# A change to a kernel

A Trainium2 kernel in raw Bass. Each change is traced through the code before it is run; then its result is given, and at the end why.

## The inputs

From the reference program:

~~~python
kernel_name = 'mk_decoder_postln_d1_seqx_r8_5c6ec9'
~~~

The reference program's inputs, by name, type and shape:

~~~text
x: float32 [16, 64, 256]
ctx_1024: float32 [16, 64, 128]
L0_attn_Wq: float32 [256, 256]
L0_attn_Wk: float32 [256, 256]
L0_attn_Wv: float32 [256, 256]
L0_attn_Wo: float32 [256, 256]
L0_attn_Wbeta: float32 [256, 16]
L0_attn_ln_w: float32 [16, 16]
L0_attn_ln_b: float32 [16, 16]
L0_attn_Wg1: float32 [256, 16]
L0_attn_Wg2: float32 [16, 256]
L0_attn_norm_w: float32 [256]
L0_xattn_Wq: float32 [256, 2048]
L0_xattn_Wk: float32 [128, 2048]
L0_xattn_Wv: float32 [128, 2048]
L0_xattn_Wo: float32 [2048, 256]
L0_xattn_gq: float32 [128]
L0_xattn_gk: float32 [128]
L0_ffn_w_gate_up: float32 [1408, 256]
L0_ffn_w_down: float32 [256, 704]
~~~

## The kernel

This version passes the check below. Parts that the changes do not touch are left out, as marked.

~~~python
from contextlib import ExitStack
import concourse.bass as bass
from concourse import mybir
F32 = mybir.dt.float32
BF16 = mybir.dt.bfloat16
ALU = mybir.AluOpType
ACT = mybir.ActivationFunctionType
AX = mybir.AxisListType
P = 128
B, T, D = 16, 64, 256
H, DH, C = 16, 16, 16
NCH = T // C
KT = D // P
XH, XD, CD = 16, 128, 128
FF = 704
NT = B * T // P
CW = KT * B * C
G = KT * B
# ... lines 19 to 22 left out
ROUND = 12582912.0
TTT_EPS, RMS_EPS, LN_EPS, Q_EPS = 1e-6, 1e-5, 1e-5, 1e-8
# ... lines 25 to 31 stand in the diff
    with stack:
        slab_words = 53200
        stack.enter_context(nc.sbuf_tensor("slab", [P, slab_words], F32))
        base = nc.sbuf_base - slab_words * 4
        cursor = [0]
        at_of = {}
        def place(name, words, dtype=F32, parts=P, over=None):
            n = words if dtype == F32 else words * 2
            if over:
                at_of[name] = at_of[over]
                return nc.alloc_sbuf_tensor_at(name, [parts, n], dtype, offset=base + at_of[over] * 4)
            at_of[name] = cursor[0]
            t = nc.alloc_sbuf_tensor_at(name, [parts, n], dtype, offset=base + cursor[0] * 4)
            cursor[0] += (words + 7) // 8 * 8
            assert cursor[0] <= slab_words, (name, cursor[0])
            return t
# ... lines 48 to 51 left out
        tri = place("tri", C)
        eps_t = place("eps_t", 8)
        mhalf = place("mhalf", 16)
# ... lines 55 to 61 stand in the diff
        s2 = place("s2", D)
        wo = place("wo", KT * D)
        ogt = place("ogt", KT * B * T)
        kt_at = cursor[0]
        kt = place("kt", XH * B * T)
        after_kt = cursor[0]
        cursor[0] = kt_at
# ... lines 69 to 73 left out
        assert cursor[0] <= kt_at + 6 * XH * P
        cursor[0] = kt_at + 6 * XH * P
# ... lines 76 to 81 stand in the diff
        ak = place("ak", G * (C + 32), over="ctx2")
        ttt_at = cursor[0]
        kq = place("kq", NCH * G * 2 * C)
# ... lines 85 to 91 stand in the diff
        qbR = place("qbR", NCH * CW)
        sgR = place("sgR", NCH * CW)
        negeta = place("negeta", NCH * G)
# ... lines 95 to 109 left out
        prelim_end = cursor[0]
        cursor[0] = chain_at
# ... lines 112 to 119 left out
        m12 = place("m12", 2 * G)
        m1, m2 = m12[:, 0:G], m12[:, G:2 * G]
# ... lines 122 to 127 stand in the diff
        winv = place("winv", 16)
        ksq = place("ksq", 2 * BANK)
        cursor[0] = at_of["wR"]
        rr = place("rr", D)
        assert cursor[0] <= chain_at
        cursor[0] = chain_at
        qt = place("qt", XH * P)
        pr = place("pr", 2 * XH * T)
# ... lines 136 to 140 left out
        xq = place("xq", D // 2, BF16)
        xqt = place("xqt", KT * P // 2, BF16)
        hqt = place("hqt", NK2 * P // 2, BF16)
        rkb = place("rkb", 2 * XH * T)
        pt, x2, st6, mv, rstd, am, inv, sx, sh, qf, yd, x3 = late.values()
        cursor[0] = at_of["kq"] + NT * D
        x1t = place("x1t", 2 * KT * P)
# ... lines 148 to 154 stand in the diff
        for n, at in enumerate((at_of["pR"], at_of["qbR"], at_of["sgR"], at_of["pR"] + KT * BANK)):
            cursor[0] = at
            xwq.append(place("xwq%d" % n, KT * BANK))
        cursor[0] = at_of["qbR"] + KT * BANK
        us = place("us", FF)
        assert cursor[0] <= at_of["sgR"]
# ... lines 161 to 166 stand in the diff
        def bank(n, w=BANK, at=0):
# ... lines 168 to 173 stand in the diff
                sems[name] = stack.enter_context(nc.semaphore(name))
            return sems[name]
        def groups(ap, w):
            return ap.rearrange("p (g w) -> p g w", w=w)
        def spread(ap, n, w):
            return ap.rearrange("p (g o) -> p g o", o=1).broadcast_to([P, n, w])
# ... lines 180 to 193 left out
        for kind, by in (("k", "dve"), ("q", "act"), ("v", "dve")):
# ... lines 195 to 197 left out
        for half in range(2):
# ... lines 199 to 216 left out
        def emptied_by(n):
            by = jobs[n][2]
            return sem("prep_" + by), sum(1 for j in jobs[:n + 1] if j[2] == by)
# ... lines 220 to 233 stand in the diff
            by = turns[at][3]
            return sem("turn_" + by), sum(1 for t in turns[:at + 1] if t[3] == by)
# ... lines 236 to 247 stand in the diff
            def load(dst, src, name):
                sp.dma_start(dst, src).then_inc(sem("ld_" + name), 16)
# ... lines 250 to 258 left out
            for t, v in ((wR, ln_w.rearrange("h e -> (h e)")), (bR, ln_b.rearrange("h e -> (h e)"))):
                for j in range(4):
# ... lines 261 to 268 stand in the diff
            load(gks[:, 0:1], gk.rearrange("(p o) -> p o", o=1), "gain")
# ... lines 270 to 273 left out
            def roots_to_rows(half):
                sp.wait_ge(sem("k_rooted"), half + 1)
                krow = (krow0, krow1)[half]
                for odd in range(2):
                    at = 64 * half + 32 * odd
                    sp.dma_start(kroot[half].rearrange("b (r o) t -> o r b t", o=2)[odd],
                                 krow[at:at + XH // 2, :].rearrange("p (b t) -> p b t", t=T)).then_inc(sem("k_rows_out"), 16)
                sp.wait_ge(sem("k_rows_out"), 32 * (half + 1))
                sp.dma_start(kinv[:, half * T:(half + 1) * T], kroot[half].rearrange("b h t -> (b h) t")).then_inc(sem("k_roots_in"), 16)
            def scales_out(half):
                sp.wait_ge(sem("k_inverted"), half + 1)
                sp.dma_start(kscale[half * B // 2:(half + 1) * B // 2, :].rearrange("b (h t) -> (b h) t", t=T),
                             kinv[:, half * T:(half + 1) * T]).then_inc(sem("k_scales_out"), 16)
            def scale_rows(i):
                sp.wait_ge(sem("k_scales_out"), 16 * (i // 4 + 1))
                if i >= 2:
                    sp.wait_ge(sem("s_read"), i - 1)
                for b2 in range(2):
                    sp.dma_start(rkb[b2 * T:(b2 + 1) * T, (i % 2) * XH * T:(i % 2 + 1) * XH * T],
                                 kscale[2 * i + b2:2 * i + b2 + 1, :].broadcast_to([T, XH * T])).then_inc(sem("ld_rkb%d" % (i % 2)), 16)
# ... lines 294 to 316 stand in the diff
                    t = i - 3
                    sp.wait_ge(sem("x3_ready"), t + 1)
# ... lines 319 to 324 stand in the diff
        def _(pe):
            mm = nc.tensor.matmul
            def wait(pair):
                pe.wait_ge(*pair)
            def open_job(kind, *key):
                n = index_of[(kind, key)]
                if n >= 8:
                    wait(emptied_by(n - 8))
# ... lines 333 to 365 left out
            for hh in range(KT):
# ... lines 367 to 373 stand in the diff
                    b = n * 8 + t
                    last = nc.tensor.transpose(bank(bk, T, t * T), ctx2[0:T, b * CD:(b + 1) * CD], ident[0:T, 0:T])
# ... lines 376 to 390 left out
            for n in range(4):
# ... lines 392 to 394 left out
                lo, hi = (0, 6) if part == 0 else (6, NW1)
# ... lines 396 to 421 left out
            def key_sum(n):
                half, h = n // XH, n % XH
                rows = slice(64 * half + 32 * (h % 2), 64 * half + 32 * (h % 2) + 32)
                pe.wait_ge(sem("k_squared"), n + 1)
# ... lines 426 to 443 stand in the diff
                        yield g, j, slice(32 * j, 32 * j + 32)
# ... lines 445 to 471 left out
            wait(emptied_by(max(n for n in range(len(jobs)) if n % 8 == 4)))
            scores_ttt(0, 0)
# ... lines 474 to 501 stand in the diff
                    wait(turn_emptied(*turns[at - 2][:3]))
                return 6 + at % 2
            def turn_done(ins):
                ins.then_inc(sem("turn_done"), 1)
            def q_quarter(i, qn):
                n = 4 * i + qn
                if qn == 0:
                    pe.wait_ge(sem("tp_evac"), tp_of[("x1t", i, 0)] + 1)
# ... lines 510 to 520 left out
                    pe.wait_ge(sem("tp_evac"), n - 1)
                return 2 + n % 2
            def q_transpose(i, n):
                pe.wait_ge(sem("q_evac"), 4 * i + n + 1)
                bk = open_tp("qt", i, n)
                for t in range(4):
                    last = nc.tensor.transpose(bank(bk, P, t * P), qtok[:, (n % 2) * BANK + t * P:(n % 2) * BANK + (t + 1) * P], ident[:, :])
                last.then_inc(sem("tp_done"), 1)
            def p_transpose(i):
                pe.wait_ge(sem("p_ready"), i + 1)
                for n in range(2):
                    bk = open_tp("pt", i, n)
                    for t in range(4):
                        col = (i % 2) * XH * T + (n * 4 + t) * P
                        last = nc.tensor.transpose(bank(bk, P, t * P), pr[:, col:col + P], ident[:, :])
                    last.then_inc(sem("tp_done"), 1)
            def scores(i):
                pe.wait_ge(sem("tp_evac"), tp_of[("qt", i, 3)] + 1)
                if i >= 1:
                    pe.wait_ge(sem("s_read"), i)
                for h in range(XH):
                    for b2 in range(2):
                        last = mm(ps[b2 * T:(b2 + 1) * T, 4 * BANK + h * T:4 * BANK + (h + 1) * T],
# ... lines 544 to 569 stand in the diff
                o = bank(bk).bitcast(BF16)
                for k in range(KT):
                    last = nc.tensor.transpose(o[:, k * P:(k + 1) * P], xq[:, k * P:(k + 1) * P], ident_b[:, :])
                last.then_inc(sem("tp_done"), 1)
            def gate_up(i, pieces):
                pe.wait_ge(sem("tp_evac"), tp_of[("xqt", i, 0)] + 1)
# ... lines 576 to 583 left out
                pe.wait_ge(sem("hq_ready"), i + 1)
# ... lines 585 to 589 left out
                last.then_inc(sem("tp_done"), 1)
            def ffn_down(i):
                pe.wait_ge(sem("tp_evac"), tp_of[("hqt", i, 0)] + 1)
# ... lines 593 to 597 left out
            def ttt_out(i):
                bk = open_turn("wo", i)
                for k in range(KT):
                    last = mm(bank(bk, D), ogt[:, k * B * T + i * P:k * B * T + (i + 1) * P], wo[:, k * D:(k + 1) * D],
                              start=k == 0, stop=k == KT - 1)
                turn_done(last)
            def x1_transpose(i):
                pe.wait_ge(sem("x1_ready"), i + 1)
                bk = open_tp("x1t", i, 0)
                for k in range(KT):
                    last = nc.tensor.transpose(bank(bk, P, k * P), xn[:, i * D + k * P:i * D + (k + 1) * P], ident[:, :])
                last.then_inc(sem("tp_done"), 1)
# ... lines 610 to 615 stand in the diff
                    q_quarter(i, 0)
                if last3:
# ... lines 618 to 660 stand in the diff
            act.wait_ge(sem("wg2_zero"), 1)
# ... lines 662 to 709 left out
            for n in range(4):
                bk = job_at("w1t", n)
                k, part = n // 2, n % 2
                lo, hi = (0, 6) if part == 0 else (6, NW1)
# ... lines 714 to 737 left out
            for k in range(KT):
                A(wo[:, k * D:(k + 1) * D], wo[:, k * D:(k + 1) * D], ACT.Copy, scale=nwc[:, k:k + 1]).then_inc(sem("wo_scaled"), 1)
            A(gks[:, 1:2], gks[:, 0:1], ACT.Copy, scale=gqs[:, 0:1]).then_inc(sem("gains"), 1)
            act.wait_ge(sem("gains"), 1)
            act.wait_ge(sem("consts"), 2)
            def key_roots(half):
                act.wait_ge(sem("k_summed"), (half + 1) * XH)
# ... lines 745 to 763 stand in the diff
            def state_root(c, h):
                own = slice(h * B, (h + 1) * B)
                root_of(vs[:, own], sdc[:, own], "vs_ready", 2 * (c - 1) + h + 1, "sd_ready")
            def output_square(c):
                act.wait_ge(sem("qh_read"), 2 * c + 2)
                A(osq[:, :], qhR[:, :], ACT.Square).then_inc(sem("o_squared"), 1)
            def gated_square(c):
                act.wait_ge(sem("og_ready"), c + 1)
# ... lines 772 to 805 stand in the diff
                return 6 + at % 2
            def freed(ins):
                ins.then_inc(sem("turn_act"), 1)
            def q_quarter(i, qn):
# ... lines 810 to 813 left out
                if n >= 2:
                    j, m = (i, qn - 2) if qn >= 2 else (i - 1, qn + 2)
                    act.wait_ge(sem("tp_done"), tp_of[("qt", j, m)] + 1)
                if qn == 0 and i >= 1:
                    act.wait_ge(sem("rq_ready"), i)
# ... lines 819 to 822 left out
            def tp_out(kind, i, n=0):
                at = tp_of[(kind, i, n)]
                src = bank(2 + at % 2)
                act.wait_ge(sem("tp_done"), at + 1)
# ... lines 827 to 838 left out
                else:
                    if i >= 2:
# ... lines 841 to 858 stand in the diff
                        .then_inc(sem("sg_ready"), 1)
            for i, cur, prev, last2, last3, nxt, nxt2 in pipeline():
                if cur:
# ... lines 862 to 897 stand in the diff
            steps = [0]
            def step(ins):
                steps[0] += 1
                ins.then_inc(sem("dve_step"), 1)
                dve.wait_ge(sem("dve_step"), steps[0])
# ... lines 903 to 1067 left out
            for c in range(NCH):
# ... lines 1069 to 1077 left out
                    output_sums(2 * c - 1)
                    output_inverse(2 * c - 1)
# ... lines 1080 to 1086 stand in the diff
                    output_sums(2 * c)
                after_own_terms(c, 1)
# ... lines 1089 to 1104 left out
            def turn(kind, i, n=0):
                at = turn_of[(kind, i, n)]
                dve.wait_ge(sem("turn_done"), at + 1)
                return 6 + at % 2
            def freed(ins, kind, i, n=0):
                ins.then_inc(sem("turn_dve"), 1)
                dve.wait_ge(*turn_emptied(kind, i, n))
            norms = [0]
            def norm_stats(src):
                step(V.bn_stats(st6[:, 0:6], src))
                V.bn_aggr(mv[:, 0:2], st6[:, 0:6]).then_inc(sem("var_ready"), 1)
                norms[0] += 1
            def norm_apply(dst, src):
                dve.wait_ge(sem("rstd_ready"), norms[0])
                return V.tensor_scalar(dst, src, mv[:, 0:1], rstd[:, 0:1], ALU.subtract, ALU.mult)
            def quantise(dst, src, scale_to):
                step(V.tensor_reduce(am[:, 0:1], src, AX.X, ALU.max, apply_absolute_value=True))
                step(V.tensor_scalar(scale_to, am[:, 0:1], 1.0 / 127.0, Q_EPS, ALU.mult, ALU.max))
                step(V.reciprocal(inv[:, 0:1], scale_to))
                step(V.tensor_scalar(dst[0], src, inv[:, 0:1], ROUND, ALU.mult, ALU.add))
# ... lines 1125 to 1134 stand in the diff
                dve.wait_ge(sem("x3_ready"), t + 1)
            dve.wait_ge(sem("ld_x"), 64)
            for i, cur, prev, last2, last3, nxt, nxt2 in pipeline():
# ... lines 1138 to 1171 stand in the diff
                    dve.wait_ge(sem("s_read"), i + 1)
                    step(V.tensor_reduce(mx[:, :], groups(z, T), AX.X, ALU.max))
                    V.tensor_tensor(groups(z, T), groups(z, T), spread(mx[:, :], XH, T), ALU.subtract).then_inc(sem("s_shifted"), 1)
                    if i == 0:
# ... lines 1176 to 1202 stand in the diff
            steps = [0]
            def step(ins):
                steps[0] += 1
                ins.then_inc(sem("pool_step"), 1)
                pool.wait_ge(sem("pool_step"), steps[0])
            GP.memset(wg2[:, :], 0.0).then_inc(sem("wg2_zero"), 1)
# ... lines 1209 to 1272 left out
            GP.tensor_tensor(qbR[:, own], qbR[:, own], sgR[:, own], ALU.mult).then_inc(sem("out_terms"), 1)
            pool.wait_ge(sem("out_terms"), 1)
            GP.tensor_tensor(chunk4(sgR[:, own]), chunk4(sgR[:, own]), per_feature(wR[:, :]), ALU.mult).then_inc(sem("out_terms"), 1)
# ... lines 1276 to 1279 left out
            def inverse_root():
                norms[0] += 1
                pool.wait_ge(sem("var_ready"), norms[0])
                step(GP.tensor_scalar(rstd[:, 1:2], mv[:, 1:2], LN_EPS, None, ALU.add))
# ... lines 1284 to 1306 stand in the diff
_OUTS = [((B, T, D), 'float32')]
def kernel(**inputs):
# ... lines 1309 to 1314 left out
    for name in _INS:
        a = _np.ascontiguousarray(inputs[name])
        arrays[f"in_{name}_dram"] = a
        args.append(nc.dram_tensor(f"in_{name}_dram", a.shape, _mybir.dt.from_np(a.dtype), kind="ExternalInput").ap())
    for i, (shape, dtype) in enumerate(_OUTS):
        dt = _mybir.dt.from_np(_np.dtype(dtype))
        args.append(nc.dram_tensor(f"out_{i}_dram", shape, dt, kind="ExternalOutput").ap())
# ... lines 1322 to 1325 left out
~~~

## The check

Each version is built for the chip and then run in the instruction-level simulator with its race detector on. The run must end, and the outputs must be finite and agree with the reference within bounds. A version can fail by a data race, a semaphore race, a deadlock, NaN or inf, wrong values, a read of memory that it has not written, or a refusal by the build. The simulator fills memory that was never written with NaN and refuses most reads of bytes that still belong to an earlier tile.

## Change 1, to the kernel above

~~~diff
--- before.py
+++ after.py
@@ -25,7 +25,15 @@
 BANK = 512
 GW = 2 * C + 32
 NKU = 2 * XH
-KEY_PLACES = [(2, 1, 2, 2, 1), (1, 2, 1, 1, 2, 1), (1, 2, 1, 1, 2, 1), (1, 2, 3, 2)]
+NVU = 4 * B
+NLATE = 20
+NVS = NVU - NLATE
+FILLS = ([u for n in range(XH) for u in (("key", n), ("row", n))]
+         + [u for n in range(12) for u in (("key", XH + n), ("row", XH + 2 * n), ("row", XH + 2 * n + 1))]
+         + [("row", n) for n in range(XH + 24, NVS)] + [("key", n) for n in range(NKU - 4, NKU)])
+FILL_PLACES = [(0, 2, 1, 2, 2, 1, 1), (1, 3, 2, 2, 5, 2, 1), (1, 3, 2, 2, 5, 2, 1), (1, 5, 0, 4, 5, 2, 18)]
+LATE_PLACES = {-2: 4, -1: 4, 0: 12}
+assert len(FILLS) == sum(map(sum, FILL_PLACES)) and sum(LATE_PLACES.values()) == NLATE
 def decoder_block(nc, x, ctx_in, Wq, Wk, Wv, Wo, Wbeta, ln_w, ln_b, Wg1, Wg2, norm_w,
                   XWq, XWk, XWv, XWo, gq, gk, w1_in, w2_in, out):
     stack = ExitStack()
@@ -55,7 +63,9 @@
         gqs = place("gqs", 8)
         gks = place("gks", 8)
         ctx2 = place("ctx2", B * CD)
+        rvb0 = place("rvb0", XH // 2 * D, over="ctx2")
         mvo = place("mvo", XH * D)
+        rva = place("rva", XH * D, over="mvo")
         w1t = place("w1t", KT * FF, BF16)
         w2t = place("w2t", NK2 * D // 2, BF16)
         s1 = place("s1", 2 * FF)
@@ -76,6 +86,13 @@
         xt = place("xt", KT * B * T)
         xwvt = place("xwvt", XH * CD)
         assert cursor[0] <= after_kt
+        vst = []
+        for n in range(3):
+            cursor[0] = kt_at + ((4 + n) * XH + 12) * P
+            vst.append(place("vst%d" % n, BANK))
+        cursor[0] = at_of["ctx2"] + G * (C + 32)
+        vst.append(place("vst3", BANK))
+        assert cursor[0] <= at_of["mvo"]
         cursor[0] = after_kt - BANK
         krow0 = place("krow0", BANK)
         assert cursor[0] == after_kt
@@ -85,7 +102,6 @@
         xn = place("xn", NT * D, over="kq")
         xwk = place("xwk", XH * XD)
         ctxt = place("ctxt", B * T)
-        krow1 = place("krow1", BANK, over="ctxt")
         pR = place("pR", NCH * CW)
         onehot = place("onehot", 64)
         kinv = place("kinv", P)
@@ -122,6 +138,8 @@
         vs, sdc, rs, rn = (place(n, G) for n in ("vs", "sdc", "rs", "rn"))
         qhR, osq, oR = (place(n, CW) for n in ("qhR", "osq", "oR"))
         ovs, osd, ors = (place(n, G) for n in ("ovs", "osd", "ors"))
+        krow1 = place("krow1", BANK)
+        assert cursor[0] <= prelim_end
         cursor[0] = max(cursor[0], prelim_end)
         kb = place("kb", 2 * CW)
         wsc = place("wsc", 16)
@@ -148,7 +166,7 @@
         qtok = place("qtok", 2 * BANK)
         qjunk = place("qjunk", BANK)
         assert cursor[0] <= at_of["xwk"]
-        cxp = place("cxp", XH * P)
+        rvb1 = place("rvb1", XH // 2 * D)
         gs = place("gs", FF)
         assert cursor[0] <= at_of["pR"]
         xwq = []
@@ -161,6 +179,8 @@
         cursor[0] = at_of["sgR"] + KT * BANK
         sg = place("sg", FF)
         hq = place("hq", FF // 2, BF16)
+        late_st = [us[:, 0:BANK], sg[:, 0:BANK], pr[:, XH * T:XH * T + BANK], pr[:, XH * T + BANK:2 * XH * T]]
+        rows_of = [(rvb0[:, :], rvb1[:, :]), (rva[:, 0:XH // 2 * D], rva[:, XH // 2 * D:XH * D])]
         qraw_ss, rq, mx, sm, rsm = (place(n, XH) for n in ("qss", "rq", "mx", "sm", "rsm"))
         assert cursor[0] <= at_of["wR"]
         ps = stack.enter_context(nc.psum_tensor("ps", [P, 8 * BANK], F32))
@@ -168,6 +188,7 @@
             return ps[:, n * BANK + at:n * BANK + at + w]
         kroot = nc.dram_tensor("kroot", [2, B // 2, XH, T], F32).ap()
         kscale = nc.dram_tensor("kscale", [B, XH * T], F32).ap()
+        vrow = nc.dram_tensor("vrow", [B, P, XH // 2 * D], F32).ap()
         sems = {}
         def sem(name):
             if name not in sems:
@@ -220,14 +241,16 @@
         def pipeline():
             for i in range(-2, NT + 3):
                 yield i, 0 <= i < NT, 0 <= i - 1 < NT, 0 <= i - 2 < NT, 0 <= i - 3 < NT, 0 <= i + 1 < NT, 0 <= i + 2 < NT
+        def late_rows(i):
+            before = sum(n for j, n in LATE_PLACES.items() if j < i)
+            return range(before, before + LATE_PLACES.get(i, 0))
         turns = []
         for i, cur, prev, last2, last3, nxt, nxt2 in pipeline():
             turns += [("down", i - 3, 0, "dve")] * last3
-            turns += [("cp", i - 1, n, "act") for n in range(2)] * prev
+            turns += [("gu", i - 2, n, "dve") for n in range(4)] * last2
             turns += [("wo", i + 2, 0, "dve")] * nxt2
-            turns += [("cp", i - 1, n, "act") for n in range(2, 4)] * prev
-            turns += [("gu", i - 2, n, "dve") for n in range(4)] * last2
             turns += [("y", i - 1, 0, "dve")] * prev
+            turns += [("row", n, 0, "act") for n in late_rows(i)]
         turn_of = {t[:3]: n for n, t in enumerate(turns)}
         def turn_emptied(kind, i, n=0):
             at = turn_of[(kind, i, n)]
@@ -236,12 +259,19 @@
         tps = []
         for i, cur, prev, last2, last3, nxt, nxt2 in pipeline():
             tps += [("hqt", i - 3, 0)] * last3
+            tps += [("xqt", i - 2, 0)] * last2
+            tps += [("qt", i, 0), ("qt", i, 1), ("qt", i, 2)] * cur
             tps += [("pt", i - 1, 0), ("pt", i - 1, 1)] * prev
-            tps += [("qt", i, 0), ("qt", i, 1), ("qt", i, 2)] * cur
-            tps += [("xqt", i - 2, 0)] * last2
             tps += [("qt", i, 3)] * cur
             tps += [("x1t", i + 1, 0)] * nxt
         tp_of = {t: n for n, t in enumerate(tps)}
+        def fill_emptied(f):
+            kind, n = FILLS[f]
+            return sem("key_emptied" if kind == "key" else "row_staged"), n + 1
+        def rows_stored(n):
+            return sem("rows_stored%d" % (n % 4)), 16 * (n // 4 + 1)
+        def late_stored(n):
+            return sem("late_stored%d" % (n % 4)), 16 * (n // 4 + 1)
         block = stack.enter_context(nc.Block())
         @block.sync
         def _(sp):
@@ -261,8 +291,7 @@
                     src = v.rearrange("(o a j w) -> o j a w", o=1, j=4, w=32)[:, j]
                     load(t[32 * j:32 * j + 32, :].rearrange("p (a w) -> p a w", w=32), src.broadcast_to([32, KT, 32]), "vec")
             load(w2n[:, :].rearrange("p (k n) -> p k n", n=FF), w2_in.rearrange("(k p) n -> p k n", p=P), "w2")
-            for half in range(2):
-                load(ctx2[half * T:(half + 1) * T, :].rearrange("p (b c) -> p b c", c=CD), ctx_in.rearrange("b s c -> s b c"), "ctx")
+            load(ctx2[0:T, :].rearrange("p (b c) -> p b c", c=CD), ctx_in.rearrange("b s c -> s b c"), "ctx")
             load(xwv[:, :], XWv, "xwv")
             load(xwo[:, :].rearrange("p (h n) -> p h n", n=D), XWo.rearrange("(h p) n -> p h n", p=XD), "xwo")
             load(xwk[:, :], XWk, "xwk")
@@ -294,23 +323,56 @@
             def load_xwq(qn):
                 load(xwq[qn][:, :].rearrange("p (k n) -> p k n", k=KT),
                      XWq[:, qn * BANK:(qn + 1) * BANK].rearrange("(k p) n -> p k n", p=P), "xwq%d" % qn)
-            roots_to_rows(0)
+            def store_rows(lo, hi):
+                for n in range(lo, hi):
+                    sp.wait_ge(sem("row_staged"), n + 1)
+                    b, m = n // 4, n % 4
+                    sp.dma_start(vrow[b, :, m * BANK:(m + 1) * BANK], vst[n % 4][:, :]).then_inc(sem("rows_stored%d" % (n % 4)), 16)
+            def store_late(n):
+                sp.wait_ge(*turn_emptied("row", n))
+                b, m = (NVS + n) // 4, (NVS + n) % 4
+                sp.dma_start(vrow[b, :, m * BANK:(m + 1) * BANK], late_st[n % 4]).then_inc(sem("late_stored%d" % (n % 4)), 16)
+            def load_rows(t, b2):
+                b = 2 * t + b2
+                for n in range(4 * b, 4 * b + 4):
+                    if n < NVS:
+                        sp.wait_ge(*rows_stored(n))
+                    else:
+                        sp.wait_ge(*late_stored(n - NVS))
+                if t >= 2:
+                    sp.wait_ge(sem("turn_done"), turn_of[("y", t - 2, 0)] + 1)
+                sp.dma_start(rows_of[t % 2][b2], vrow[b]).then_inc(sem("ld_rows%d" % (t % 2)), 16)
+            store_rows(0, 13)
             sp.wait_ge(sem("mg_done"), 2 * 2)
             load_xwq(0)
             load_x()
-            scales_out(0)
+            store_rows(13, 17)
+            roots_to_rows(0)
+            store_rows(17, 24)
             sp.wait_ge(sem("og_ready"), 2)
             load_xwq(1)
             load_xwq(2)
-            roots_to_rows(1)
+            store_rows(24, 36)
+            scales_out(0)
+            store_rows(36, NVS)
             sp.wait_ge(sem("mg_done"), 2 * NCH)
             load_xwq(3)
+            sp.wait_ge(*rows_stored(NVS - 1))
+            load_rows(0, 0)
+            sp.wait_ge(sem("key_done"), NKU)
+            load_rows(0, 1)
             sp.wait_ge(sem("k_summed"), NKU)
             scale_rows(0)
-            for half in range(2):
-                load(ctx2[half * T:(half + 1) * T, :].rearrange("p (b c) -> p b c", c=CD), ctx_in.rearrange("b s c -> s b c"), "ctx")
             scale_rows(1)
+            roots_to_rows(1)
+            for n in range(0, 8):
+                store_late(n)
             scales_out(1)
+            for n in range(8, NLATE):
+                store_late(n)
+            sp.wait_ge(sem("turn_done"), turn_of[("row", NLATE - 1, 0)] + 1)
+            for b2 in range(2):
+                load_rows(1, b2)
             o = out.rearrange("b t d -> (b t) d")
             for i in range(NT + 3):
                 if i >= 3:
@@ -319,6 +381,9 @@
                     sp.dma_start(o[t * P:(t + 1) * P, :], x3[:, (t % 2) * D:(t % 2 + 1) * D]).then_inc(sem("stored%d" % (t % 2)), 16)
                 if i + 2 < NT:
                     scale_rows(i + 2)
+                if 2 <= i + 1 < NT:
+                    for b2 in range(2):
+                        load_rows(i + 1, b2)
             sp.wait_ge(sem("stored0"), 16 * (NT // 2))
             sp.wait_ge(sem("stored1"), 16 * (NT // 2))
         @block.tensor
@@ -367,7 +432,7 @@
                 for half in range(2):
                     bk = open_job("gate", hh, half)
                     done(mm(bank(bk), wg2[:, hh * P:(hh + 1) * P], bgt[:, half * BANK:(half + 1) * BANK], start=True, stop=True))
-            pe.wait_ge(sem("ld_ctx"), 32)
+            pe.wait_ge(sem("ld_ctx"), 16)
             for n in range(2):
                 bk = open_job("ctxt", n)
                 for t in range(8):
@@ -426,18 +491,28 @@
                 at = 31 - h // 2
                 mm(bank(5)[rows, :], onehot[:, at:at + 32], ksq[:, (n % 2) * BANK:(n % 2 + 1) * BANK],
                    start=h < 2, stop=h >= XH - 2).then_inc(sem("k_summed"), 1)
-            def key_unit(n):
-                if n == 0:
-                    pe.wait_ge(sem("ld_xwk"), 16)
-                if n < NKU:
+            def row_unit(bk, n):
+                b, m = n // 4, n % 4
+                for odd in range(2):
+                    last = mm(ps[odd * T:(odd + 1) * T, bk * BANK:(bk + 1) * BANK], ctxt[:, b * T:(b + 1) * T],
+                              mvo[:, :].rearrange("p (h n) -> p h n", n=D)[:, 4 * m + odd:4 * m + odd + 3:2], start=True, stop=True)
+                return last
+            def fill_unit(f):
+                kind, n = FILLS[f]
+                bk = 6 + f % 2
+                if f >= 2:
+                    wait(fill_emptied(f - 2))
+                if kind == "row":
+                    row_unit(bk, n).then_inc(sem("row_done"), 1)
+                else:
+                    if n == 0:
+                        pe.wait_ge(sem("ld_xwk"), 16)
                     half, h = n // XH, n % XH
-                    if n >= 2:
-                        pe.wait_ge(sem("key_emptied"), n - 1)
-                    mm(bank(6 + n % 2), xwk[:, h * XD:(h + 1) * XD], ctxt[:, half * BANK:(half + 1) * BANK], start=True, stop=True)\
+                    mm(bank(bk), xwk[:, h * XD:(h + 1) * XD], ctxt[:, half * BANK:(half + 1) * BANK], start=True, stop=True)\
                         .then_inc(sem("key_done"), 1)
-                if n >= 2 and n % 2 == 0:
-                    key_sum(n - 2)
-                    key_sum(n - 1)
+                    if n >= 2 and n % 2 == 0:
+                        key_sum(n - 2)
+                        key_sum(n - 1)
             def tiles(h):
                 for g in range(h * B, (h + 1) * B):
                     for j in range(4):
@@ -474,28 +549,28 @@
             scores_ttt(0, 1)
             for by in ("act", "dve"):
                 pe.wait_ge(sem("prep_" + by), sum(1 for j in jobs if j[2] == by))
-            units = iter(range(NKU + 1))
-            def keys(n):
+            units = iter(range(len(FILLS)))
+            def fills(n):
                 for _ in range(n):
-                    key_unit(next(units))
+                    fill_unit(next(units))
             for c in range(NCH):
-                places = iter(KEY_PLACES[c])
+                places = FILL_PLACES[c]
                 if c >= 1:
                     state_products(c, 0)
-                    keys(next(places))
+                    fills(places[0])
                     state_products(c, 1)
-                keys(next(places))
+                fills(places[1])
                 if c < NCH - 1:
                     scores_ttt(c + 1, 0)
-                    keys(next(places))
+                    fills(places[2])
                     scores_ttt(c + 1, 1)
-                keys(next(places))
+                fills(places[3])
                 own_terms(c, 0)
-                keys(next(places))
+                fills(places[4] + places[5])
                 own_terms(c, 1)
-                for n in places:
-                    keys(n)
-            key_unit(next(units))
+                fills(places[6])
+            key_sum(NKU - 2)
+            key_sum(NKU - 1)
             def open_turn(kind, i, n=0):
                 at = turn_of[(kind, i, n)]
                 if at >= 2:
@@ -544,26 +619,18 @@
                                   qt[:, h * P + b2 * T:h * P + (b2 + 1) * T],
                                   kt[:, (i * XH + h) * P + b2 * T:(i * XH + h) * P + (b2 + 1) * T], start=True, stop=True)
                 last.then_inc(sem("sc_done"), 1)
-            def context_sum(i, n):
-                b2, odd = n // 2, n % 2
-                if n == 0:
-                    pe.wait_ge(sem("tp_evac"), tp_of[("pt", i, 1)] + 1)
-                    if i == 0:
-                        pe.wait_ge(sem("ld_ctx"), 64)
-                bk = open_turn("cp", i, n)
-                rows = slice(odd * T, odd * T + T)
-                b = 2 * i + b2
-                turn_done(mm(bank(bk), ctx2[rows, b * CD:(b + 1) * CD],
-                             pt[rows, :].rearrange("p (h q) -> p h q", q=P)[:, :, b2 * T:(b2 + 1) * T], start=True, stop=True))
-            def attention_out(i, heads):
-                for h in heads:
-                    if h == 0:
-                        wait(turn_emptied("cp", i, 3))
-                        open_turn("y", i)
-                    last = mm(bank(6 + turn_of[("y", i, 0)] % 2, D), cxp[:, h * P:(h + 1) * P], mvo[:, h * D:(h + 1) * D],
-                              start=h == 0, stop=h == XH - 1)
-                if h == XH - 1:
-                    turn_done(last)
+            def late_row(n):
+                bk = open_turn("row", n)
+                turn_done(row_unit(bk, NVS + n))
+            def attend(i):
+                pe.wait_ge(sem("tp_evac"), tp_of[("pt", i, 1)] + 1)
+                pe.wait_ge(sem("ld_rows%d" % (i % 2)), 32 * (i // 2 + 1))
+                bk = open_turn("y", i)
+                for hp in range(XH // 2):
+                    for b2 in range(2):
+                        last = mm(ps[b2 * T:(b2 + 1) * T, bk * BANK:bk * BANK + D], pt[:, hp * P + b2 * T:hp * P + (b2 + 1) * T],
+                                  rows_of[i % 2][b2][:, hp * D:(hp + 1) * D], start=hp == 0, stop=hp == XH // 2 - 1)
+                turn_done(last)
             def x_transpose_q(i):
                 pe.wait_ge(sem("xq_ready"), i + 1)
                 bk = open_tp("xqt", i, 0)
@@ -610,6 +677,7 @@
             pe.wait_ge(sem("o_feat"), NCH)
             pe.wait_ge(sem("wo_scaled"), KT)
             pe.wait_ge(sem("key_emptied"), NKU)
+            pe.wait_ge(sem("row_staged"), NVS)
             pe.wait_ge(sem("k_rooted"), 2)
             for i, cur, prev, last2, last3, nxt, nxt2 in pipeline():
                 if cur:
@@ -618,43 +686,33 @@
                     h_transpose(i - 3)
                 if cur:
                     q_quarter(i, 1)
-                if prev:
-                    p_transpose(i - 1)
                 if last3:
                     ffn_down(i - 3)
-                if cur:
-                    q_quarter(i, 2)
-                    q_transpose(i, 0)
-                if prev:
-                    context_sum(i - 1, 0)
-                    context_sum(i - 1, 1)
-                if cur:
-                    q_quarter(i, 3)
-                    q_transpose(i, 1)
-                if nxt2:
-                    ttt_out(i + 2)
-                if prev:
-                    context_sum(i - 1, 2)
-                if cur:
-                    q_transpose(i, 2)
                 if last2:
                     x_transpose_q(i - 2)
-                if prev:
-                    context_sum(i - 1, 3)
-                if last2:
                     gate_up(i - 2, range(0, 2))
                 if cur:
-                    q_transpose(i, 3)
+                    q_transpose(i, 0)
+                    q_quarter(i, 2)
                 if last2:
                     gate_up(i - 2, range(2, 4))
                 if cur:
+                    q_transpose(i, 1)
+                    q_quarter(i, 3)
+                if nxt2:
+                    ttt_out(i + 2)
+                if cur:
+                    q_transpose(i, 2)
+                if prev:
+                    p_transpose(i - 1)
+                    attend(i - 1)
+                if cur:
+                    q_transpose(i, 3)
                     scores(i)
-                if prev:
-                    attention_out(i - 1, range(0, 8))
                 if nxt:
                     x1_transpose(i + 1)
-                if prev:
-                    attention_out(i - 1, range(8, XH))
+                for n in late_rows(i):
+                    late_row(n)
         @block.scalar
         def _(act):
             A = nc.scalar.activation
@@ -745,19 +803,28 @@
                 rows = slice(64 * half, 64 * half + 64)
                 A((krow0, krow1)[half][rows, :], bank(5)[rows, :], ACT.Sqrt, bias=eps_t[rows, 1:2], scale=1.0 / XD)\
                     .then_inc(sem("k_rooted"), 1)
-            def key_unit(n):
-                if n < NKU:
-                    half, h = n // XH, n % XH
-                    act.wait_ge(sem("key_done"), n + 1)
-                    if n >= 2:
-                        act.wait_ge(sem("k_summed"), n - 1)
-                    A(ksq[:, (n % 2) * BANK:(n % 2 + 1) * BANK], bank(6 + n % 2), ACT.Square).then_inc(sem("k_squared"), 1)
-                    if n == XH + 12:
-                        act.wait_ge(sem("k_rows_out"), 32)
-                    o = kt[:, :].rearrange("p (i h t) -> p h i t", h=XH, t=P)[:, h, half * 4:half * 4 + 4]
-                    A(o, bank(6 + n % 2).rearrange("p (i t) -> p i t", t=P), ACT.Copy, scale=gks[:, 1:2]).then_inc(sem("key_emptied"), 1)
-                if n >= XH and n % XH == 0:
-                    key_roots(n // XH - 1)
+            def fill_unit(f):
+                kind, n = FILLS[f]
+                bk = 6 + f % 2
+                if kind == "row":
+                    act.wait_ge(sem("row_done"), n + 1)
+                    if n >= 4:
+                        act.wait_ge(*rows_stored(n - 4))
+                    A(vst[n % 4][:, :], bank(bk), ACT.Copy).then_inc(sem("row_staged"), 1)
+                    return
+                half, h = n // XH, n % XH
+                act.wait_ge(sem("key_done"), n + 1)
+                if n >= 2:
+                    act.wait_ge(sem("k_summed"), n - 1)
+                A(ksq[:, (n % 2) * BANK:(n % 2 + 1) * BANK], bank(bk), ACT.Square).then_inc(sem("k_squared"), 1)
+                if n == XH + 12:
+                    act.wait_ge(sem("k_rows_out"), 32)
+                    for r in range(NVS - 4, NVS):
+                        act.wait_ge(*rows_stored(r))
+                o = kt[:, :].rearrange("p (i h t) -> p h i t", h=XH, t=P)[:, h, half * 4:half * 4 + 4]
+                A(o, bank(bk).rearrange("p (i t) -> p i t", t=P), ACT.Copy, scale=gks[:, 1:2]).then_inc(sem("key_emptied"), 1)
+                if n == XH:
+                    key_roots(0)
             def root_of(src, dst, ready, n, done):
                 act.wait_ge(sem(ready), n)
                 A(dst, src, ACT.Sqrt, bias=eps_t[:, 0:1], scale=1.0 / DH).then_inc(sem(done), 1)
@@ -772,34 +839,36 @@
                 A(osq[:, :], oR[:, :], ACT.Square).then_inc(sem("o_squared"), 1)
             def output_root(n):
                 root_of(ovs[:, :], osd[:, :], "ovs_ready", n, "osd_ready")
-            units = iter(range(NKU + 1))
-            def keys(n):
+            units = iter(range(len(FILLS)))
+            def fills(n):
                 for _ in range(n):
-                    key_unit(next(units))
+                    fill_unit(next(units))
             for c in range(NCH):
-                places = KEY_PLACES[c]
+                places = FILL_PLACES[c]
                 if c == 0:
                     k_blocks(1)
-                    for n in places:
-                        keys(n)
+                    fills(sum(places))
                     continue
                 output_square(c - 1)
-                keys(places[0])
+                fills(places[0])
                 state_root(c, 0)
                 if c < NCH - 1:
                     k_blocks(c + 1)
-                keys(places[1])
+                fills(sum(places[1:4]))
                 output_root(2 * c - 1)
                 state_root(c, 1)
-                for n in places[2:-2]:
-                    keys(n)
+                fills(places[4])
                 gated_square(c - 1)
-                keys(places[-2])
+                fills(places[5])
                 output_root(2 * c)
-                keys(places[-1])
-            key_unit(next(units))
+                if c < NCH - 1:
+                    fills(places[6])
+            fills(3)
             output_root(2 * NCH - 1)
+            fills(5)
             output_root(2 * NCH)
+            fills(FILL_PLACES[NCH - 1][6] - 8)
+            key_roots(1)
             def turn(kind, i, n=0):
                 at = turn_of[(kind, i, n)]
                 act.wait_ge(sem("turn_done"), at + 1)
@@ -841,18 +910,18 @@
                         act.wait_ge(sem("q_done"), 4 * (i - 2) + 4)
                     ins = A(x1t[:, (i % 2) * D:(i % 2 + 1) * D], src[:, 0:D], ACT.Copy)
                 ins.then_inc(sem("tp_evac"), 1)
-            def context_out(i, n):
-                b2, odd = n // 2, n % 2
-                bk = turn("cp", i, n)
-                if n == 0 and i >= 1:
-                    act.wait_ge(sem("turn_done"), turn_of[("y", i - 1, 0)] + 1)
-                o = cxp[:, :].rearrange("p (h r q) -> p r h q", r=2, q=P)[:, odd, :, b2 * T:(b2 + 1) * T]
-                freed(A(o, bank(bk).rearrange("p (h q) -> p h q", q=T), ACT.Copy))
+            def late_row(n):
+                bk = turn("row", n)
+                if n >= 4:
+                    act.wait_ge(*late_stored(n - 4))
+                freed(A(late_st[n % 4], bank(bk), ACT.Copy))
             def exp_p(i):
                 act.wait_ge(sem("z_ready"), i + 1)
                 z = pr[:, (i % 2) * XH * T:(i % 2 + 1) * XH * T]
                 A(z, z, ACT.Exp, scale=XD ** -0.5).then_inc(sem("e_ready"), 1)
             def silus(i):
+                if i == 0:
+                    act.wait_ge(*late_stored(NLATE - 3))
                 for n in range(2):
                     act.wait_ge(*turn_emptied("gu", i, 2 * n))
                     A(sg[:, n * FP:(n + 1) * FP], gs[:, n * FP:(n + 1) * FP], ACT.Silu, scale=sx[:, 8 * (i % 3):8 * (i % 3) + 1])\
@@ -862,36 +931,32 @@
                     q_quarter(i, 0)
                 if last3:
                     tp_out("hqt", i - 3)
+                if i >= 2 and prev:
+                    exp_p(i - 1)
                 if cur:
                     q_quarter(i, 1)
+                if last2:
+                    tp_out("xqt", i - 2)
+                if cur:
+                    tp_out("qt", i, 0)
+                if last2:
+                    silus(i - 2)
+                if cur:
+                    q_quarter(i, 2)
+                    tp_out("qt", i, 1)
+                    q_quarter(i, 3)
+                    tp_out("qt", i, 2)
                 if prev:
                     tp_out("pt", i - 1, 0)
                     tp_out("pt", i - 1, 1)
                 if cur:
-                    tp_out("qt", i, 0)
-                    q_quarter(i, 2)
-                if prev:
-                    context_out(i - 1, 0)
-                    context_out(i - 1, 1)
-                if cur:
-                    tp_out("qt", i, 1)
-                    q_quarter(i, 3)
-                if prev:
-                    context_out(i - 1, 2)
-                if cur:
-                    tp_out("qt", i, 2)
-                if last2:
-                    tp_out("xqt", i - 2)
-                if prev:
-                    context_out(i - 1, 3)
-                if cur:
                     tp_out("qt", i, 3)
-                if last2:
-                    silus(i - 2)
                 if nxt:
                     tp_out("x1t", i + 1)
-                if cur:
-                    exp_p(i)
+                for n in late_rows(i):
+                    if n == NLATE - 6:
+                        exp_p(0)
+                    late_row(n)
         @block.vector
         def _(dve):
             V = nc.vector
@@ -1080,7 +1145,7 @@
                 chain(c, 1)
                 if c >= 1:
                     dve.wait_ge(sem("qh_used"), c)
-                if c == 2:
+                if c == 3:
                     key_scales(0)
                 after_own_terms(c, 0)
                 if c >= 1:
@@ -1125,10 +1190,15 @@
                 return V.tensor_scalar(dst[1], dst[0], ROUND, None, ALU.subtract)
             def sh_of(t):
                 return sh[:, 8 * (t % 2):8 * (t % 2) + 1]
-            def x3_out(t):
+            def late_space(n):
+                dve.wait_ge(*late_stored(NLATE - 4 + n))
+            def down_out(t):
+                bk = turn("down", t)
+                freed(V.tensor_tensor(yd[:, :], bank(bk, D), s2[:, :], ALU.mult), "down", t)
                 step(V.scalar_tensor_tensor(out=rr[:, :], in0=yd[:, :], scalar=sh_of(t), in1=x2[:, (t % 3) * D:(t % 3 + 1) * D],
                                             op0=ALU.mult, op1=ALU.add))
                 norm_stats(rr[:, :])
+            def x3_out(t):
                 if t >= 2:
                     dve.wait_ge(sem("stored%d" % (t % 2)), 16 * (t // 2))
                 norm_apply(x3[:, (t % 2) * D:(t % 2 + 1) * D], rr[:, :]).then_inc(sem("x3_ready"), 1)
@@ -1138,34 +1208,56 @@
                 if i == 0:
                     key_scales(1)
                 if last3:
-                    bk = turn("down", i - 3)
-                    freed(V.tensor_tensor(yd[:, :], bank(bk, D), s2[:, :], ALU.mult), "down", i - 3)
-                    if i != NT + 1:
-                        x3_out(i - 3)
-                if nxt2:
-                    bk = turn("wo", i + 2)
-                    freed(V.tensor_tensor(rr[:, :], bank(bk, D), xn[:, (i + 2) * D:(i + 3) * D], ALU.add), "wo", i + 2)
-                    norm_stats(rr[:, :])
+                    down_out(i - 3)
                 if last2:
                     t = i - 2
                     sc = sx[:, 8 * (t % 3):8 * (t % 3) + 1]
+                    if t == 0:
+                        late_space(0)
                     for n in range(2):
                         bk = turn("gu", t, 2 * n)
                         V.tensor_tensor(gs[:, n * FP:(n + 1) * FP], bank(bk, FP), s1[:, n * FP:(n + 1) * FP], ALU.mult).then_inc(sem("turn_dve"), 1)
                         bk = turn("gu", t, 2 * n + 1)
                         V.tensor_tensor(us[:, n * FP:(n + 1) * FP], bank(bk, FP), s1[:, FF + n * FP:FF + (n + 1) * FP], ALU.mult).then_inc(sem("turn_dve"), 1)
+                if last3:
+                    x3_out(i - 3)
+                if prev:
+                    z = pr[:, ((i - 1) % 2) * XH * T:((i - 1) % 2 + 1) * XH * T]
+                    dve.wait_ge(sem("e_ready"), i)
+                    step(V.tensor_reduce(sm[:, :], groups(z, T), AX.X, ALU.add))
+                    V.reciprocal(rsm[:, :], sm[:, :]).then_inc(sem("rsm_ready"), 1)
+                    if i == 1:
+                        dve.wait_ge(sem("rsm_ready"), 1)
+                        V.tensor_tensor(groups(z, T), groups(z, T), spread(rsm[:, :], XH, T), ALU.mult).then_inc(sem("p_ready"), 1)
                 if last2:
                     dve.wait_ge(*turn_emptied("gu", t, 3))
                     dve.wait_ge(sem("sg_ready"), 2 * t + 2)
                     step(V.scalar_tensor_tensor(out=us[:, :], in0=us[:, :], scalar=sc, in1=sg[:, :], op0=ALU.mult, op1=ALU.mult))
+                    quantise((gs[:, :], hq[:, :]), us[:, :], sh_of(t)).then_inc(sem("hq_ready"), 1)
                 if nxt2:
+                    bk = turn("wo", i + 2)
+                    freed(V.tensor_tensor(rr[:, :], bank(bk, D), xn[:, (i + 2) * D:(i + 3) * D], ALU.add), "wo", i + 2)
+                    norm_stats(rr[:, :])
                     norm_apply(xn[:, (i + 2) * D:(i + 3) * D], rr[:, :]).then_inc(sem("x1_ready"), 1)
                     dve.wait_ge(sem("x1_ready"), i + 3)
+                if prev:
+                    t = i - 1
+                    bk = turn("y", t)
+                    xo = x2[:, (t % 3) * D:(t % 3 + 1) * D]
+                    freed(V.tensor_tensor(rr[:, :], bank(bk, D), xn[:, t * D:(t + 1) * D], ALU.add), "y", t)
+                    norm_stats(rr[:, :])
+                    step(norm_apply(xo, rr[:, :]))
+                    if t >= 1:
+                        dve.wait_ge(sem("tp_done"), tp_of[("xqt", t - 1, 0)] + 1)
+                    quantise((qf[:, :], xq[:, :]), xo, sx[:, 8 * (t % 3):8 * (t % 3) + 1]).then_inc(sem("xq_ready"), 1)
                 if cur:
                     z = pr[:, (i % 2) * XH * T:(i % 2 + 1) * XH * T]
                     s = ps[:, 4 * BANK:6 * BANK]
                     dve.wait_ge(sem("sc_done"), i + 1)
                     dve.wait_ge(sem("ld_rkb%d" % (i % 2)), 32 * (i // 2 + 1))
+                    if i == 1:
+                        late_space(2)
+                        late_space(3)
                     if i >= 2:
                         dve.wait_ge(sem("tp_done"), tp_of[("pt", i - 2, 1)] + 1)
                     V.tensor_tensor(z, s, rkb[:, (i % 2) * XH * T:(i % 2 + 1) * XH * T], ALU.mult).then_inc(sem("s_read"), 1)
@@ -1176,27 +1268,6 @@
                         dve.wait_ge(sem("s_shifted"), 1)
                         dve.wait_ge(sem("rq_ready"), 1)
                         V.tensor_tensor(groups(z, T), groups(z, T), spread(rq[:, :], XH, T), ALU.mult).then_inc(sem("z_ready"), 1)
-                if last2:
-                    quantise((gs[:, :], hq[:, :]), us[:, :], sh_of(i - 2)).then_inc(sem("hq_ready"), 1)
-                    if i == NT + 1:
-                        x3_out(i - 3)
-                if cur:
-                    dve.wait_ge(sem("e_ready"), i + 1)
-                    step(V.tensor_reduce(sm[:, :], groups(z, T), AX.X, ALU.add))
-                    V.reciprocal(rsm[:, :], sm[:, :]).then_inc(sem("rsm_ready"), 1)
-                    if i == 0:
-                        dve.wait_ge(sem("rsm_ready"), 1)
-                        V.tensor_tensor(groups(z, T), groups(z, T), spread(rsm[:, :], XH, T), ALU.mult).then_inc(sem("p_ready"), 1)
-                if prev:
-                    t = i - 1
-                    bk = turn("y", t)
-                    xo = x2[:, (t % 3) * D:(t % 3 + 1) * D]
-                    freed(V.tensor_tensor(rr[:, :], bank(bk, D), xn[:, t * D:(t + 1) * D], ALU.add), "y", t)
-                    norm_stats(rr[:, :])
-                    step(norm_apply(xo, rr[:, :]))
-                    if t >= 1:
-                        dve.wait_ge(sem("tp_done"), tp_of[("xqt", t - 1, 0)] + 1)
-                    quantise((qf[:, :], xq[:, :]), xo, sx[:, 8 * (t % 3):8 * (t % 3) + 1]).then_inc(sem("xq_ready"), 1)
         @block.gpsimd
         def _(pool):
             GP = nc.gpsimd
@@ -1284,23 +1355,25 @@
                 GP.tensor_tensor(rstd[:, 0:1], rstd[:, 1:2], mhalf[:, 0:1], ALU.pow).then_inc(sem("rstd_ready"), 1)
             pool.wait_ge(sem("o_feat"), NCH)
             for i, cur, prev, last2, last3, nxt, nxt2 in pipeline():
+                if i >= 2 and prev:
+                    z = pr[:, ((i - 1) % 2) * XH * T:((i - 1) % 2 + 1) * XH * T]
+                    pool.wait_ge(sem("s_shifted"), i)
+                    GP.tensor_tensor(groups(z, T), groups(z, T), spread(rq[:, :], XH, T), ALU.mult).then_inc(sem("z_ready"), 1)
                 if last3:
                     inverse_root()
+                if i >= 2 and prev:
+                    pool.wait_ge(sem("rsm_ready"), i)
+                    GP.tensor_tensor(groups(z, T), groups(z, T), spread(rsm[:, :], XH, T), ALU.mult).then_inc(sem("p_ready"), 1)
+                if nxt2:
+                    inverse_root()
+                if prev:
+                    inverse_root()
                 if cur:
-                    z = pr[:, (i % 2) * XH * T:(i % 2 + 1) * XH * T]
+                    if i >= 1:
+                        pool.wait_ge(sem("z_ready"), i)
                     pool.wait_ge(sem("q_evac"), 4 * i + 4)
                     step(GP.tensor_scalar(rq[:, :], qraw_ss[:, :], 1.0 / XD, RMS_EPS, ALU.mult, ALU.add))
                     GP.tensor_tensor(rq[:, :], rq[:, :], mhalf[:, :], ALU.pow).then_inc(sem("rq_ready"), 1)
-                if nxt2:
-                    inverse_root()
-                if cur and i > 0:
-                    pool.wait_ge(sem("rq_ready"), i + 1)
-                    pool.wait_ge(sem("s_shifted"), i + 1)
-                    GP.tensor_tensor(groups(z, T), groups(z, T), spread(rq[:, :], XH, T), ALU.mult).then_inc(sem("z_ready"), 1)
-                    pool.wait_ge(sem("rsm_ready"), i + 1)
-                    GP.tensor_tensor(groups(z, T), groups(z, T), spread(rsm[:, :], XH, T), ALU.mult).then_inc(sem("p_ready"), 1)
-                if prev:
-                    inverse_root()
 _INS = ['x', 'ctx_1024', 'L0_attn_Wq', 'L0_attn_Wk', 'L0_attn_Wv', 'L0_attn_Wo', 'L0_attn_Wbeta', 'L0_attn_ln_w', 'L0_attn_ln_b',
         'L0_attn_Wg1', 'L0_attn_Wg2', 'L0_attn_norm_w', 'L0_xattn_Wq', 'L0_xattn_Wk', 'L0_xattn_Wv', 'L0_xattn_Wo',
         'L0_xattn_gq', 'L0_xattn_gk', 'L0_ffn_w_gate_up', 'L0_ffn_w_down']
~~~

### Trace

1. Hunks in order.
- `KEY_PLACES` becomes `FILLS`, `FILL_PLACES` and `LATE_PLACES`.
- `rvb0` goes over `ctx2`, `rva` over `mvo`. `vst0`..`vst3` go into the `kt` and `ctx2` regions.
- `krow1` moves into the chain area, and `cxp` becomes `rvb1`. `late_st` covers parts of `us`, `sg` and `pr`. DRAM gains `vrow`.
- `turns` (banks 6/7) and `tps` (banks 2/3) are reordered.
- SP: one `ctx` load, row stores and loads, `roots_to_rows` and `scales_out` moved.
- PE: `fill_unit`, `late_row`, `attend`, new pipeline order.
- ACT: fills, late rows, `exp_p` moved.
- DVE: `late_space`, `down_out`, softmax tail moved one iteration later.
- GpSimd: the `rq` and `rsm` products move to iteration i+1, and waits change.

2. Fill counts. `FILLS` has 32 + 36 + 4 + 4 = 76 entries, with NVS = 44. `FILL_PLACES` sums to 9 + 16 + 16 + 35 = 76. PE spends every place (the skipped `places[2]` for c=3 is 0). ACT takes 9, then 16, 16, then 17 + 3 + 5 + 10 = 35. The sequences agree.

3. Fill handshakes. Could PE and ACT block each other? Key 4 is f=8 and waits for f=6, which is key 3. ACT's key 3 needs `k_summed` 2, given by `key_sum(1)` at PE's key 2. Key 16 is followed by `key_sum(14)` and `key_sum(15)`, so `key_roots(0)` gets its 16. The closing `key_sum(30)` and `key_sum(31)` give 32 for `key_roots(1)`. No cycle.

4. Row staging. Row n uses `vst[n % 4]`, and ACT waits `rows_stored(n - 4)`; each slot semaphore has one DMA in flight. `kt` blocks i=4..6, h=12..15 lie under `vst0`..`vst2`. Before key 28, ACT waits for the stores of rows 40 to 43, which covers them. `vst3` fills words 1536..2047 of `ctx2`, and `ak` takes 32·48 = 1536, so the two meet exactly. The older tenants of lines 69 to 73 are left out.

5. Algebra. `row_unit` for m takes heads 4m+odd and 4m+odd+2, 512 columns, onto partitions 64·odd. In `attend`, `pt` partitions are odd·64+s, and `rows_of` has the same layout. Its two output halves lie in different quadrants, so by the Trainium skill's PSUM page their interleaved `start` groups do not clear each other's bits.

6. Row loads. `load_rows(0, 1)` into `rvb1`, over the old `xwk`, waits `key_done` 32. `load_rows(1, …)` over `mvo` waits for the last late row's `turn_done`. Later loads wait for `y` of t-2. Both DMAs of a pair count on one semaphore, but `attend` waits for the full 32 per pair. `rvb0` over `ak` follows `mg_done` 8 and `rows_stored(43)`; the last reader of `ak` is not printed.

7. Bank turns. PE's order is down, gu 0..3, wo, y, row; `turns` says the same, and DVE empties down, gu, wo, y in that order. PE's transposes run hqt, xqt, qt 0-2, pt, qt 3, x1t, as ACT empties them. At i=0, ACT's `exp_p(0)` before row 14 needs DVE's scores of i=0, and PE issued those before its late rows. SP's `scales_out(1)` sits between late stores 7 and 8 and needs only DVE's `key_scales(1)` at i=0. No deadlock.

8. Late staging. `silus(0)` waits `late_stored(17)`, slot 1 (`sg`). `late_space(0)` is row 16, slot 0 (`us`). `late_space(2)` and `late_space(3)` are rows 18 and 19 (`pr` second half), before z of i=1. These close.

9. `krow1`. Its readers finish before SP passes `wait_ge(sem("k_rows_out"), 64)`, and only then does `store_late(0)` run. ACT's row 4 waits `late_stored(0)`, so `qt` at i=0 comes after. Rows 2 and 3 go to `pr` earlier; whether `krow1` overlaps that half depends on the left-out lines 112 to 119.

10. GpSimd. The old order waited `rq_ready` at i+1 before multiplying by `rq`. The new one does, at iteration i ≥ 2:
`pool.wait_ge(sem("s_shifted"), i)` then
`GP.tensor_tensor(groups(z, T), groups(z, T), spread(rq[:, :], XH, T), ALU.mult)`.
The last GpSimd instruction of iteration i-1 is the `pow` that writes `rq` and raises `rq_ready` to i. Does anything make that write complete before the read?

11. First case, i=2. The `pow` of iteration 1 raises `rq_ready` to 2. The next compute instruction on GpSimd is the product for tile 1, after `s_shifted` ≥ 2. That increment is DVE's subtract at i=1, behind `sc_done`, `ld_rkb1`, the late stores and `mx`. DVE waits `rq_ready` only under `if i == 0`, for value 1. PE's `scores(1)` waits `tp_evac` and `s_read`. ACT waits `rq_ready` 2 only in `q_quarter(2, 0)`, which is after what `scores(1)` needs. So no path from `rq_ready` 2 reaches this `s_shifted`.

12. Other routes. DVE's `rstd_ready` waits concern `inverse_root` calls issued before this `pow`. In iteration 2 the first GpSimd instruction is the product itself (`last3` is false, and `inverse_root` stands after it anyway). The new `pool.wait_ge(sem("z_ready"), i)` orders the next overwrite of `rq` after its read, not this read after its write. The same gap recurs for a middle tile and at i=NT.

13. Does queue order suffice? The Trainium skill's GPSIMD page says completion does not hold back the next Pool instruction. Its stale-read warning is for partitions of a different core, and here each core reads its own partitions, so on silicon this read may well be sound. The check demands an order by semaphore: this kernel waits on its own engine for such pairs, as in `step(GP.tensor_scalar(rq…))` before the `pow`, and in `pool.wait_ge(sem("out_terms"), 1)` after another product. The gap stays open.

14. Remaining GpSimd and DVE moves. The `rsm` product waits `rsm_ready` i, which comes through DVE and ACT after `z_ready`, so its z is ordered. `rr` is held from `down_out` to `x3_out` with no writer between; `x3_out` closes with its own `x3_ready` wait. Inverse roots run down, wo, y as DVE's norms do.

15. Weighing. Values, counts and turns agree. The one printed fault is the unordered write and read of `rq` on GpSimd from i=2 onward, present on every schedule as a missing edge, with `krow1` against `pr` a lesser, unseen possibility. The forecast is a data race on `rq`. The doubt is whether the detector counts two instructions of one in-order engine as ordered.

Verdict before the run: it fails with a data race (chance of passing: 34 in 100).

### Result

The version failed with a data race.

~~~text
RaceCondition: Single-core race (core 0)
READ(rq_168) without proper synchronization with prior op WRITE(rq_168) which is Pool instruction #69, but this READ is only synchronized with Pool instructions through #68.
Prior Instruction I-5701 :  PL TensorTensor wait:S[pool_step]>=25 out=[dt.float32@rq_168_set:[[16, 128], [1, 16]]] in=[dt.float32@rq_168_set:[[16, 128], [1, 16]], dt.float32@mhalf_55_set:[[16, 128], [1, 16]]] op=AluOpType.pow  update:S[rq_ready]++1
Current Instruction I-5703 :  PL TensorTensor wait:S[s_shifted]>=2 out=[dt.float32@pr_138_set+1024:[[2048, 128], [1, 1024]]] in=[dt.float32@pr_138_set+1024:[[2048, 128], [1, 1024]], dt.float32@rq_168_set:[[16, 128], [1, 16], [0, 64]]] op=AluOpType.mult  update:S[z_ready]++1
~~~

## Trying a fix

Steps 10 to 12 found this fault. The message's write is the `pow` of iteration 1, Pool instruction #69, raising `rq_ready` to 2; its read is tile 1's product, with `s_shifted` at 2 but Pool known only through #68. The product needs a wait for `rq_ready` at i.

~~~diff
--- before.py
+++ after.py
@@ -1358,4 +1358,5 @@
                 if i >= 2 and prev:
                     z = pr[:, ((i - 1) % 2) * XH * T:((i - 1) % 2 + 1) * XH * T]
+                    pool.wait_ge(sem("rq_ready"), i)
                     pool.wait_ge(sem("s_shifted"), i)
                     GP.tensor_tensor(groups(z, T), groups(z, T), spread(rq[:, :], XH, T), ALU.mult).then_inc(sem("z_ready"), 1)
~~~

At iteration i, GpSimd has already issued the `pow` of tile i-1, which raises `rq_ready` to i, so the wait orders every such read and cannot deadlock. No count or space changes. The first message may hide a later fault: `krow1` against `pr`, the readers of `ak` before `rvb0`, or a wait lost in the reordered softmax. Those keep the forecast well below certainty. Chance of passing: 77 in 100.

The patched version passed the check.

The run confirms that the wait closes the reported race and that no second fault appeared in the simulator; the patched version was not run on a chip. The patch supplies the missing order and keeps the change. The printed code shows no other read of `rq` to mend. The forecast's worries over `krow1` and `ak` rested on left-out lines.

## Why change 1 failed

The rule comes from the message: for the check, Pool queue order alone does not order a write and a later read, so a semaphore path or an explicit drain must order them. Before the change, `pool.wait_ge(sem("rq_ready"), i + 1)` protected the same product.

On a chip likely only the checker objects: both operands are printed with 128 partitions and start at partition 0, so each core reads its own rows, and the Trainium skill's GPSIMD page warns of rows that a different core wrote.

The trace in hindsight. The forecast before the first run was right. Steps 10 to 12 decided it and hold. Step 13 held that the check demands an order by semaphore, and step 15 still doubted whether the detector counts one engine's queue as an order; the result settles that it does not for this pair.

Steps 4, 6 and 9 rested on left-out lines: older tenants of the staging space, the last reader of `ak`, and the place of `krow1` against `pr`. The patched version keeps those lines unchanged and no race was reported there, which settles them for the simulator only.

To carry over. When an instruction on GpSimd is moved, check that its wait for the same engine's earlier write moves with it; a wait on another engine's count serves only if that count follows a wait for the write, directly or through a chain of waits.
